# A change to a kernel

A Trainium2 kernel in Tile. Each change is traced through the code before it is run; then its result is given, and at the end why.

## The inputs

From the reference program:

~~~python
kernel_name = 'mk_flamingo_gated_d2_seqx_r8_573f72'
~~~

The reference program's inputs, by name, type and shape:

~~~text
x: float32 [8, 128, 512]
ctx_4096: float32 [8, 128, 512]
mask_BxSxS2_bk0: bool [8, 128, 128]
g_xattn: float32 [2]
g_ffn: float32 [2]
L0_xattn_position_bias: float32 [32, 128, 128]
L0_xattn_ln_weight: float32 [512]
L0_xattn_w_q: float32 [4096, 512]
L0_xattn_w_k: float32 [4096, 512]
L0_xattn_w_v: float32 [4096, 512]
L0_xattn_w_out: float32 [512, 4096]
L0_ffn_qweight: int32 [64, 512]
L0_ffn_qzeros: int32 [4, 64]
L0_ffn_scales: float32 [4, 512]
L0_ffn_bias: float32 [512]
L1_xattn_Wq_w: float32 [512, 512]
L1_xattn_Wq_b: float32 [512]
L1_xattn_Wk_w: float32 [512, 512]
L1_xattn_Wk_b: float32 [512]
L1_xattn_fn_w: float32 [512]
L1_xattn_qn_w: float32 [512]
L1_xattn_kn_w: float32 [512]
L1_ffn_base_W: float32 [512, 512]
L1_ffn_base_b: float32 [512]
L1_ffn_router_W: float32 [15, 512]
L1_ffn_router_b: float32 [15]
L1_ffn_A: float32 [8, 16, 512]
L1_ffn_B: float32 [8, 512, 16]
L1_ffn_expert_map: int32 [15]
~~~

## The kernel

This version passes the check below.

~~~python
from contextlib import ExitStack
import concourse.bass as bass
import concourse.tile as tile
from concourse import mybir
from concourse.masks import make_identity
from concourse._compat import with_exitstack
F32 = mybir.dt.float32
F32R = mybir.dt.float32r
I32 = mybir.dt.int32
U8 = mybir.dt.uint8
AF = mybir.ActivationFunctionType
ALU = mybir.AluOpType
AX = mybir.AxisListType
P = 128
NB = 8
D = 512
NDC = D // P
H = 32
NP = H // 2
NU = 2 * H
HALF = NB // 2
NR = 15
NE = 8
RANK = 16
MASKED = 1e30
BANKS = {"mm": 3, "sc": 2, "tp": 1, "av": 2}
RAWS = 4
VS = 10
ATS = 5
TAGS = {"s": 3, "raw": RAWS, "at": ATS, "wo": 8, "v": VS, "pr": 4, "sel": 4, "k": 1, "q": 1, "pT": 2}
def pipeline(chains):
    chains, running = list(chains), []
    while chains or running:
        if chains:
            running.append(chains.pop(0))
        left = []
        for c in running:
            try:
                next(c)
                left.append(c)
            except StopIteration:
                pass
        running = left
@with_exitstack
def kernel_body(
    ctx: ExitStack,
    tc: tile.TileContext,
    x: bass.AP,
    cx: bass.AP,
    ctxT: bass.AP,
    mask: bass.AP,
    g_xattn: bass.AP,
    g_ffn: bass.AP,
    pbias: bass.AP,
    ln_w: bass.AP,
    wq: bass.AP,
    wk: bass.AP,
    wv: bass.AP,
    wo: bass.AP,
    qweight: bass.AP,
    qzeros: bass.AP,
    scales: bass.AP,
    f0_bias: bass.AP,
    wq1: bass.AP,
    bq1: bass.AP,
    wk1: bass.AP,
    bk1: bass.AP,
    fn_w: bass.AP,
    fn_wp: bass.AP,
    qn_wp: bass.AP,
    kn_wp: bass.AP,
    base_w: bass.AP,
    base_b: bass.AP,
    router_w: bass.AP,
    router_b: bass.AP,
    lora_a: bass.AP,
    lora_b: bass.AP,
    expert_map: bass.AP,
    out: bass.AP,
):
    nc = tc.nc
    sb = ctx.enter_context(tc.tile_pool(name="sb", bufs=1))
    small = ctx.enter_context(tc.tile_pool(name="small", bufs=3))
    psum = ctx.enter_context(tc.tile_pool(name="psum", bufs=1, space=bass.MemoryType.PSUM))
    def keep(shape, name, dtype=F32):
        return sb.tile(shape, dtype, tag=name, name=name)
    def slot(shape, tag, name, bufs, dtype=F32):
        return sb.tile(shape, dtype, tag=tag, name=name, bufs=bufs)
    def ptile(shape, tag, name):
        return psum.tile(shape, F32, tag=tag, name=name, bufs=BANKS[tag])
    def wide(t):
        return t.bitcast(F32)
    def split(high, low, src, low_engine=None):
        nc.scalar.copy(high, src)
        (low_engine or nc.vector).tensor_tensor(low, src, wide(high), ALU.subtract)
    def product(out, terms, start=True, stop=True):
        n = len(terms)
        for i, ((lh, ll), (rh, rl)) in enumerate(terms):
            first, last = start and i == 0, stop and i == n - 1
            nc.tensor.matmul(out, lhsT=lh, rhs=rh, start=first, stop=False)
            nc.tensor.matmul(out, lhsT=lh, rhs=rl, start=False, stop=False)
            nc.tensor.matmul(out, lhsT=ll, rhs=rh, start=False, stop=last)
    raws = {}
    def load(key, src):
        t = slot([P, D], "raw", f"raw_{key}", RAWS)
        nc.sync.dma_start(out=t, in_=src)
        raws[key] = t
    def split_weight(key, tag, bufs, low_engine=None):
        t = raws.pop(key)
        high = slot([P, D], tag, f"{key}_h", bufs, F32R)
        low = slot([P, D], tag, f"{key}_l", bufs, F32R)
        split(high, low, t, low_engine or nc.gpsimd)
        return high, low
    wkqs, wvs, wos, biases = {}, {}, {}, {}
    def plan(u):
        p, r = divmod(u, 4)
        if r % 2 == 0:
            h = u // 2 + 1
            return [("wk", h, wk[:, h]), ("wq", h, wq[:, h])] if h < H else []
        if r == 1:
            if p + 1 == NP:
                return []
            return [(f"wv{j}", p + 1, wv[:, p + 1, 2 * j : 2 * j + 2]) for j in range(2)]
        return [("wo", 2 * p + j, wo[:, 2 * p + j]) for j in range(2)]
    def load_unit(u):
        if u < NU:
            for kind, i, src in plan(u):
                load(f"{kind}_{i}", src)
    def split_unit(u):
        for kind, i, _ in plan(u):
            key = f"{kind}_{i}"
            if kind in ("wk", "wq"):
                wkqs[kind, i] = split_weight(key, "wkq", 8)
            elif kind == "wo":
                wos[i] = split_weight(key, "wo", 8)
            else:
                wvs[i, int(kind[2])] = split_weight(key, "wv", 8)
    def load_bias(g):
        if g < H // 4:
            t = slot([P, 4, P], "bias", f"bias_{g}", 2)
            nc.sync.dma_start(out=t, in_=pbias[:, g * 4 : (g + 1) * 4])
            biases[g] = t
    cxT = [slot([P, 2, NDC, HALF * P], "cx", f"cxT{i}", 2, F32R) for i in range(2)]
    xqT = [slot([P, 2, NDC, HALF * P], "xq", f"xqT{i}", 2, F32R) for i in range(2)]
    cx_raw = {}
    def load_ctx(half):
        for dc in range(NDC):
            t = slot([P, HALF * P], "v", f"cxraw{half}{dc}", VS)
            nc.sync.dma_start(out=t, in_=ctxT[:, dc, half * HALF * P : (half + 1) * HALF * P])
            cx_raw[half, dc] = t
    def split_ctx(half):
        for dc in range(NDC):
            split(
                cxT[half][:, 0, dc, :], cxT[half][:, 1, dc, :], cx_raw.pop((half, dc)),
                nc.vector if dc % 2 == 0 else nc.gpsimd,
            )
    load("wk_0", wk[:, 0])
    load_ctx(0)
    for j in range(2):
        load(f"wv{j}_0", wv[:, 0, 2 * j : 2 * j + 2])
    xs = [keep([P, D], f"x{b}") for b in range(NB)]
    for b in range(HALF):
        nc.sync.dma_start(out=xs[b], in_=x[b])
    load("wq_0", wq[:, 0])
    gates_in = keep([P, 4], "gates_in")
    nc.sync.dma_start(out=gates_in[:, 0:2], in_=g_xattn.partition_broadcast(P))
    nc.sync.dma_start(out=gates_in[:, 2:4], in_=g_ffn.partition_broadcast(P))
    lnw = keep([P, NDC], "lnw")
    nc.sync.dma_start(out=lnw, in_=ln_w)
    load_ctx(1)
    for b in range(HALF, NB):
        nc.sync.dma_start(out=xs[b], in_=x[b])
    mask_u8 = keep([P, NB, P], "mask_u8", U8)
    nc.sync.dma_start(out=mask_u8, in_=mask.rearrange("b q k -> q b k"))
    load_bias(0)
    ident = keep([P, P], "ident")
    make_identity(nc, ident)
    neghalf = keep([P, NB], "neghalf")
    nc.gpsimd.memset(neghalf, -0.5)
    tg = keep([P, 4], "tg")
    nc.scalar.activation(tg, gates_in, AF.Tanh)
    tgx0, tgx1, tgf0, tgf1 = (tg[:, i : i + 1] for i in range(4))
    def inverse_root(dst, ss, eps):
        nc.gpsimd.tensor_scalar(ss, ss, 1.0 / D, eps, ALU.mult, ALU.add)
        rsqrt(dst, ss)
    def rsqrt(dst, src):
        nc.gpsimd.tensor_tensor(dst, src, neghalf[:, : src.shape[1]], ALU.pow)
    def over_free(w, n=P):
        return w.unsqueeze(2).to_broadcast([P, NDC, n])
    wkqs["wk", 0] = split_weight("wk_0", "wkq", 8)
    split_ctx(0)
    for j in range(2):
        wvs[0, j] = split_weight(f"wv{j}_0", "wv", 8)
    def prep(half):
        bs = range(half * HALF, (half + 1) * HALF)
        mv = small.tile([P, HALF, 2], F32, tag="mv", name=f"mv_{half}")
        for j, b in enumerate(bs):
            st = small.tile([P, 6], F32, tag="st", name=f"st_{b}")
            nc.vector.bn_stats(st, xs[b])
            nc.vector.bn_aggr(mv[:, j, :], st)
        var = mv[:, :, 1]
        ve, r1, ms, r2 = (
            small.tile([P, HALF], F32, tag=n, name=f"{n}_{half}") for n in ("ve", "r1", "ms", "r2")
        )
        nc.vector.tensor_scalar_add(ve, var, 1e-5)
        rsqrt(r1, ve)
        nc.vector.tensor_tensor(ms, var, r1, ALU.mult)
        nc.vector.tensor_tensor(ms, ms, r1, ALU.mult)
        nc.vector.tensor_scalar_add(ms, ms, 1e-5)
        rsqrt(r2, ms)
        for j, b in enumerate(bs):
            h0 = slot([P, D], "s", f"h0_{b}", 3)
            nc.vector.tensor_scalar(
                h0, xs[b], mv[:, j, 0:1], r1[:, j : j + 1], ALU.subtract, ALU.mult
            )
            xq_b = slot([P, D], "t", f"xq_{b}", 1)
            nc.scalar.activation(xq_b, h0, AF.Copy, scale=r2[:, j : j + 1])
            nc.vector.scalar_tensor_tensor(xs[b], h0, tgx0, xs[b], ALU.mult, ALU.add)
            tp = ptile([P, NDC, P], "tp", f"tpx_{b}")
            for dc in range(NDC):
                nc.tensor.transpose(tp[:, dc, :], xq_b[:, bass.ts(dc, P)], ident)
            xw = slot([P, NDC, P], "at", f"xw_{b}", ATS)
            nc.vector.tensor_tensor(xw, tp, over_free(lnw), ALU.mult)
            cols = bass.ts(j, P)
            split(xqT[half][:, 0, :, cols], xqT[half][:, 1, :, cols], xw, nc.gpsimd)
    mneg = keep([P, NB, P], "mneg")
    anykey = keep([P, NB], "anykey")
    def prep_mask():
        nc.vector.tensor_scalar(mneg, mask_u8, -1.0, MASKED, ALU.add, ALU.mult)
        nc.vector.tensor_reduce(anykey, mask_u8, AX.X, ALU.max)
    vs, attns, probs, scored = {}, {}, {}, {}
    def project_v(p, b):
        half, j = divmod(b, HALF)
        ps = ptile([P, 2, 2 * P], "mm", f"psv_{p}_{b}")
        for n in range(2):
            cols = bass.ts(j + n, P)
            product(
                ps[:, n, :],
                [
                    (
                        tuple(cxT[half][:, i, dc, cols] for i in range(2)),
                        tuple(w[:, bass.ts(dc % 2, 2 * P)] for w in wvs[p, dc // 2]),
                    )
                    for dc in range(NDC)
                ],
            )
        vh = slot([P, 2, 2 * P], "v", f"vh_{p}_{b}", VS, F32R)
        vl = slot([P, 2, 2 * P], "v", f"vl_{p}_{b}", VS, F32R)
        split(vh, vl, ps)
        for i in range(2):
            vs[p, b + i] = vh[:, i, :], vl[:, i, :]
    def project(u, what, between=None):
        h, half = divmod(u, 2)
        wh, wl = wkqs[f"w{what}", h]
        src = (xqT if what == "q" else cxT)[half]
        ps = ptile([P, HALF * P], "mm", f"ps{what}_{u}")
        terms = [
            ((wh[:, bass.ts(dc, P)], wl[:, bass.ts(dc, P)]), (src[:, 0, dc, :], src[:, 1, dc, :]))
            for dc in range(NDC)
        ]
        product(ps, terms[:2], stop=False)
        if between is not None:
            between()
        product(ps, terms[2:], start=False)
        t = slot([P, HALF, 2, P], what, f"{what}_{u}", 1, F32R)
        split(t[:, :, 0, :], t[:, :, 1, :], ps.rearrange("p (b t) -> p b t", b=HALF))
        return t
    def add_masks(u):
        h, half = divmod(u, 2)
        s = slot([P, HALF, P], "s", f"s_{u}", 3)
        nc.gpsimd.tensor_tensor(
            s,
            mneg[:, half * HALF : (half + 1) * HALF, :],
            biases[h // 4][:, h % 4, :].unsqueeze(1).to_broadcast([P, HALF, P]),
            ALU.add,
        )
        return s
    def both(out, lhs, rhs):
        for i in range(2):
            nc.tensor.matmul(out, lhsT=lhs[i], rhs=rhs, start=(i == 0), stop=(i == 1))
    def scores(u, q, k, s):
        half = u % 2
        bs = slice(half * HALF, (half + 1) * HALF)
        for i in range(2):
            ps = ptile([P, 2, 2, P], "sc", f"sc_{u}_{i}")
            for j in range(2):
                b = 2 * i + j
                both(ps[:, j], (q[:, b, 0, :], q[:, b, 1, :]), k[:, b].rearrange("p i t -> p (i t)"))
            for part in range(2):
                two = s[:, 2 * i : 2 * i + 2, :]
                nc.vector.tensor_tensor(two, ps[:, :, part, :], two, ALU.add)
        nm = small.tile([P, HALF], F32, tag="nm", name=f"nm_{u}")
        nc.vector.tensor_reduce(nm, s, AX.X, ALU.max, negate=True)
        sm = small.tile([P, HALF], F32, tag="sm", name=f"sm_{u}")
        for j in range(HALF):
            nc.scalar.activation(
                s[:, j, :], s[:, j, :], AF.Exp, bias=nm[:, j : j + 1], accum_out=sm[:, j : j + 1]
            )
        rs = small.tile([P, HALF], F32, tag="rs", name=f"rs_{u}")
        nc.vector.reciprocal(rs, sm)
        nc.vector.tensor_tensor(rs, rs, anykey[:, bs], ALU.mult)
        nc.vector.tensor_tensor(s, s, rs.unsqueeze(2).to_broadcast([P, HALF, P]), ALU.mult)
        probs[u] = s
    def transpose_probs(u):
        s = probs.pop(u)
        tp = ptile([P, HALF, P], "tp", f"tpp_{u}")
        for j in range(HALF):
            nc.tensor.transpose(tp[:, j, :], s[:, j, :], ident)
        t = slot([P, HALF, 2, P], "pT", f"pT_{u}", 2, F32R)
        split(t[:, :, 0, :], t[:, :, 1, :], tp)
        probs[u] = t
    def attend(u):
        h, half = divmod(u, 2)
        pT = probs.pop(u)
        cols = bass.ts(h % 2, P)
        a = slot([P, 2, HALF, P], "at", f"a_{u}", ATS, F32R)
        ah, al = a[:, 0], a[:, 1]
        t = slot([P, HALF, P], "t", f"t_{u}", 1)
        for i in range(2):
            two = slice(2 * i, 2 * i + 2)
            av = ptile([P, 2, 2, P], "av", f"av_{u}_{i}")
            for j in range(2):
                b = 2 * i + j
                vh, vl = vs[h // 2, half * HALF + b]
                both(av[:, j], (vh[:, cols], vl[:, cols]), pT[:, b].rearrange("p i t -> p (i t)"))
            nc.scalar.copy(ah[:, two], av[:, :, 0, :])
            nc.vector.tensor_tensor(t[:, two], av[:, :, 0, :], wide(ah[:, two]), ALU.subtract)
            nc.vector.tensor_tensor(al[:, two], av[:, :, 1, :], t[:, two], ALU.add)
        attns[h, half] = ah, al
    cols_all = keep([P, NB, 60], "cols")
    places = {}
    def col(name, b, n=1):
        if name not in places:
            places[name] = sum(m for _, m in places.values()), n
        at, n = places[name]
        assert at + n <= 60
        return cols_all[:, b, at : at + n]
    def add_to_x(b, ps, factor, then=None):
        out = {} if then is None else {"accum_out": col(f"sum{then}", b)}
        nc.vector.scalar_tensor_tensor(xs[b], ps, factor, xs[b], ALU.mult, ALU.add, **out)
    def project_out(p, b):
        half, j = divmod(b, HALF)
        ps = ptile([P, D], "mm", f"pso_{p}_{b}")
        product(
            ps,
            [
                (tuple(a[:, j, :] for a in attns[h, half]), wos[h])
                for h in (2 * p, 2 * p + 1)
            ],
        )
        add_to_x(b, ps, tgx0, "h1" if p == NP - 1 else None)
    def load_cx(b):
        t = slot([P, D], "cxb", f"cxb_{b}", 2)
        nc.sync.dma_start(out=t, in_=cx[b])
        return t
    def context_norms(b):
        t = load_cx(b)
        r = rcs[:, b : b + 1]
        nc.scalar.activation(t, t, AF.Square, accum_out=r)
        nc.vector.tensor_scalar(r, r, 1.0 / D, 1e-6, ALU.mult, ALU.add)
        rsqrt(r, r)
    def unpack_weights():
        qw = slot([P, D], "bias", "qw", 2, I32)
        sc = slot([P, D], "cxb", "scl", 2)
        qz = keep([P, 64], "qz", I32)
        for half in range(2):
            nc.sync.dma_start(out=qw[bass.ts(half, 64), :], in_=qweight)
            for g in range(4):
                rows = bass.ds(half * 64 + g * 16, 16)
                nc.sync.dma_start(out=qz[rows, :], in_=qzeros[g].partition_broadcast(16))
                nc.sync.dma_start(out=sc[rows, :], in_=scales[g].partition_broadcast(16))
        zi = slot([P, 64, 8], "raw", "zi", RAWS, I32)
        for j in range(8):
            nc.vector.tensor_scalar(
                zi[:, :, j], qz, 4 * j, 15, ALU.logical_shift_right, ALU.bitwise_and
            )
        zf = slot([P, D], "cxb", "zf", 2)
        nc.vector.tensor_scalar_add(zf, zi.rearrange("p c j -> p (c j)"), 1.0)
        parts = []
        for jj in range(NDC):
            wi = slot([P, D], "raw", f"wi_{jj}", RAWS, I32)
            for half in range(2):
                rows = bass.ts(half, 64)
                nc.vector.tensor_scalar(
                    wi[rows, :],
                    qw[rows, :],
                    4 * (4 * half + jj),
                    15,
                    ALU.logical_shift_right,
                    ALU.bitwise_and,
                )
            w = slot([P, D], "raw", f"wf_{jj}", RAWS)
            nc.vector.tensor_tensor(w, wi, zf, ALU.subtract)
            nc.gpsimd.tensor_tensor(w, w, sc, ALU.mult)
            high = slot([P, D], "wv", f"wfh{jj}", 8, F32R)
            low = slot([P, D], "wv", f"wfl{jj}", 8, F32R)
            split(high, low, w)
            parts.append((high, low))
        return parts
    rcs = keep([P, NB], "rcs")
    fnw_p, knw, qnw = (keep([P, NDC], n) for n in ("fnw_p", "knw", "qnw"))
    for t, src in ((fnw_p, fn_wp), (knw, kn_wp), (qnw, qn_wp)):
        nc.sync.dma_start(out=t, in_=src)
    load_unit(0)
    for u in range(NU + 1):
        p, r = divmod(u, 4)
        load_unit(u + 1)
        if u < NU:
            if u % 8 == 3:
                load_bias(u // 8 + 1)
            split_unit(u)
            k = project(u, "k")
        if p > 0:
            project_out(p - 1, 2 * r)
        if u == 0:
            project_v(0, 0)
            project_v(0, 2)
            prep(0)
            wkqs["wq", 0] = split_weight("wq_0", "wkq", 8)
            split_ctx(1)
        elif u == 1:
            project_v(0, 4)
            prep(1)
        elif u == 2:
            project_v(0, 6)
        elif r == 3 and p + 1 < NP:
            project_v(p + 1, 0)
        elif r < 3 and p < NP:
            project_v(p, 2 + 2 * r)
        turn = (lambda: transpose_probs(u - 1)) if u > 0 else None
        if u < NU:
            q = project(u, "q", turn)
        else:
            turn()
        if p > 0:
            project_out(p - 1, 2 * r + 1)
        if u == 0:
            prep_mask()
        if 8 <= u < 8 + NB:
            context_norms(u - 8)
        if u == NU - 5:
            w_ffn = unpack_weights()
        if u < NU:
            s = add_masks(u)
        if u > 0:
            attend(u - 1)
        if u < NU:
            scores(u, q, k, s)
    for b in range(2, NB):
        project_out(NP - 1, b)
    def load_row(name, src):
        t = slot([P, D], "v", name, VS)
        nc.sync.dma_start(out=t, in_=src.partition_broadcast(P))
        return t
    def load_small(shape, name, src, dtype=F32):
        t = keep(shape, name, dtype)
        nc.sync.dma_start(out=t, in_=src)
        return t
    bk = load_row("bk", bk1)
    bias0 = load_row("bias0", f0_bias)
    bq = load_row("bq", bq1)
    bb = load_row("bb", base_b)
    fnw = load_row("fnw", fn_w)
    def load_matrix(name, src, tag, scale=None, beside=None, low_engine=None):
        parts = []
        for dc in range(NDC):
            load(f"{name}{dc}", src[:, dc, :])
            t = raws.pop(f"{name}{dc}")
            n = D if beside is None else D + beside.shape[2]
            high = slot([P, n], tag, f"{name}h{dc}", 8, F32R)
            low = slot([P, n], tag, f"{name}l{dc}", 8, F32R)
            if scale is None:
                split(high[:, :D], low[:, :D], t, low_engine or nc.gpsimd)
            else:
                c = scale[:, dc : dc + 1]
                nc.scalar.activation(high, t, AF.Copy, scale=c)
                nc.vector.scalar_tensor_tensor(low, t, c, wide(high), ALU.mult, ALU.subtract)
            if beside is not None:
                split(high[:, D:], low[:, D:], beside[:, dc, :])
            parts.append((high, low))
        return parts
    wk1_p = load_matrix("wk1", wk1, "wkq", fnw_p)
    qkn = keep([P, NDC], "qkn")
    nc.vector.tensor_tensor(qkn, qnw, knw, ALU.mult)
    nc.vector.tensor_scalar(bias0, bias0, tgf0, None, ALU.mult)
    nc.vector.tensor_scalar(bb, bb, tgf1, None, ALU.mult)
    def transposed(b, name, src):
        tp = ptile([P, NDC, P], "av", f"tp{name}_{b}")
        for dc in range(NDC):
            nc.tensor.transpose(tp[:, dc, :], src[:, bass.ts(dc, P)], ident)
        return tp
    def work(b, name, tag, shape=(P, D), dtype=F32):
        return slot(list(shape), tag, f"{name}_{b}", TAGS[tag], dtype)
    def parts_of(b, name, src):
        t = work(b, name, "at", (P, NDC, 2, P), F32R)
        split(t[:, :, 0, :], t[:, :, 1, :], src)
        return t
    def layernorm(b, name, gate=None):
        negm = col(f"nm{name}", b)
        nc.scalar.mul(negm, col(f"sum{name}", b), -1.0 / D)
        t = work(b, name, "s")
        src, dst = xs[b], t
        if name == "h1":
            dst = t.rearrange("p (jj a r) -> p r a jj", jj=NDC, a=2)
            src = src.rearrange("p (r a jj) -> p r a jj", a=2, jj=NDC)
        nc.scalar.activation(dst, src, AF.Identity, bias=negm)
        ss = col(f"ss{name}", b)
        nc.scalar.activation(work(b, f"junk{name}", "k"), xs[b], AF.Square, bias=negm, accum_out=ss)
        yield
        r = col(f"r{name}", b)
        inverse_root(r, ss, 1e-5)
        rg = r
        if gate is not None:
            rg = col(f"rg{name}", b)
            nc.gpsimd.tensor_tensor(rg, r, gate, ALU.mult)
        tp = transposed(b, name, t)
        hT = parts_of(b, f"{name}T", tp)
        yield
        return hT, r, rg
    def add_row(b, row):
        for n in range(2):
            cols = bass.ts(n, D // 2)
            nc.gpsimd.tensor_tensor(xs[b][:, cols], xs[b][:, cols], row[:, cols], ALU.add)
    def dense(b, name, hT, ws):
        ps = ptile([P, D], "mm", f"ps{name}_{b}")
        product(ps, [((hT[:, dc, 0, :], hT[:, dc, 1, :]), ws[dc]) for dc in range(NDC)])
        return ps
    def inverse_rms(b, name, src):
        junk = work(b, f"junk{name}", "q")
        ss = col(f"ss{name}", b)
        nc.scalar.activation(junk, src, AF.Square, accum_out=ss)
        r = col(f"ir{name}", b)
        inverse_root(r, ss, 1e-6)
        return r
    kTs = [slot([P, NDC, HALF, 2, P], "xq", f"kT{i}", 2, F32R) for i in range(2)]
    fns = {}
    def keys(b):
        half, j = divmod(b, HALF)
        ps = ptile([P, D], "mm", f"psk_{b}")
        cols = bass.ts(j, P)
        product(
            ps,
            [
                (tuple(cxT[half][:, i, dc, cols] for i in range(2)), wk1_p[dc])
                for dc in range(NDC)
            ],
        )
        k = work(b, "k", "s")
        nc.vector.scalar_tensor_tensor(k, ps, rcs[:, b : b + 1], bk, ALU.mult, ALU.add)
        yield
        r2 = inverse_rms(b, "k", k)
        yield
        nc.scalar.activation(k, k, AF.Copy, scale=r2)
        yield
        tp = transposed(b, "k", k)
        kw = work(b, "kw", "pT", (P, NDC, P))
        nc.vector.tensor_tensor(kw, tp, over_free(qkn), ALU.mult)
        split(kTs[half][:, :, j, 0, :], kTs[half][:, :, j, 1, :], kw)
        yield
    def values(b):
        half, j = divmod(b, HALF)
        if j == 0:
            fns[half] = slot([P, 2, HALF, D], "cx", f"fn{half}", 2, F32R)
        t = load_cx(b)
        nc.vector.scalar_tensor_tensor(t, t, rcs[:, b : b + 1], fnw, ALU.mult, ALU.mult)
        split(fns[half][:, 0, j, :], fns[half][:, 1, j, :], t)
    def ffn0(b):
        hT, _, rg = yield from layernorm(b, "h1", tgf0)
        add_row(b, bias0)
        ps = dense(b, "f0", hT, w_ffn)
        add_to_x(b, ps, rg, "h2")
        yield
    def xattn1(b):
        half, j = divmod(b, HALF)
        hT, rh, _ = yield from layernorm(b, "h2")
        ps = dense(b, "q", hT, wq1_p)
        q = work(b, "q", "wo")
        nc.vector.scalar_tensor_tensor(q, ps, rh, bq, ALU.mult, ALU.add)
        r = inverse_rms(b, "q", q)
        nc.gpsimd.tensor_scalar_mul(r, r, float(D) ** -0.5)
        yield
        tp = transposed(b, "q", q)
        qT = parts_of(b, "qT", tp)
        yield
        sc = ptile([P, 2, P], "sc", f"s1_{b}")
        for n in range(2 * NDC):
            fc, i = divmod(n, 2)
            nc.tensor.matmul(
                sc.rearrange("p i t -> p (i t)"),
                lhsT=qT[:, fc, i, :],
                rhs=kTs[half][:, fc, j].rearrange("p i t -> p (i t)"),
                start=(n == 0),
                stop=(n == 2 * NDC - 1),
            )
        p = work(b, "p1", "wo", (P, P))
        nc.scalar.copy(p, sc[:, 0, :])
        nc.vector.tensor_tensor(p, sc[:, 1, :], p, ALU.add)
        nm = col("nm1", b)
        nc.vector.tensor_reduce(nm, p, AX.X, ALU.max, negate=True)
        nc.vector.tensor_tensor(nm, nm, r, ALU.mult)
        yield
        sm = col("sm1", b)
        nc.scalar.activation(p, p, AF.Exp, bias=nm, scale=r, accum_out=sm)
        rs = col("rs1", b)
        nc.vector.reciprocal(rs, sm)
        nc.vector.tensor_tensor(rs, rs, tgx1, ALU.mult)
        yield
        tp = ptile([P, P], "tp", f"tpp1_{b}")
        nc.tensor.transpose(tp, p, ident)
        pT = work(b, "pT1", "v", (P, 2, P), F32R)
        split(pT[:, 0, :], pT[:, 1, :], tp)
        yield
        av = ptile([P, D], "mm", f"av1_{b}")
        product(av, [((pT[:, 0, :], pT[:, 1, :]), (fns[half][:, 0, j, :], fns[half][:, 1, j, :]))])
        add_to_x(b, av, rs, "h3")
        yield
    NS = (D + NR + 1) // 2
    def ffn1(b):
        hT, rh, rg = yield from layernorm(b, "h3", tgf1)
        add_row(b, bb)
        pss = [ptile([P, NS], "mm", f"o{i}_{b}") for i in range(2)]
        for i in (1, 0):
            product(
                pss[i],
                [
                    (
                        (hT[:, dc, 0, :], hT[:, dc, 1, :]),
                        tuple(w[:, i * NS : (i + 1) * NS] for w in bw[dc]),
                    )
                    for dc in range(NDC)
                ],
            )
        pr = work(b, "pr", "pr", (P, 2, NR))
        p, left = pr[:, 0, :], pr[:, 1, :]
        nc.vector.scalar_tensor_tensor(
            p, pss[1][:, D - NS : D - NS + NR], rh, rb, ALU.mult, ALU.add
        )
        nm = col("nmr", b)
        nc.vector.tensor_reduce(nm, p, AX.X, ALU.max, negate=True)
        sm = col("smr", b)
        nc.scalar.activation(p, p, AF.Exp, bias=nm, accum_out=sm)
        o = work(b, "out", "raw")
        for i, n in ((1, D - NS), (0, NS)):
            cols = slice(i * NS, i * NS + n)
            nc.vector.scalar_tensor_tensor(
                o[:, cols], pss[i][:, :n], rg, xs[b][:, cols], ALU.mult, ALU.add
            )
        rs = col("rsr", b)
        nc.vector.reciprocal(rs, sm)
        nc.vector.tensor_tensor(rs, rs, rh, ALU.mult)
        nc.vector.tensor_scalar(p, p, rs, None, ALU.mult)
        top = col("top", b, 8)
        nc.vector.max(top, p)
        nc.vector.match_replace(left, top, p, -1.0)
        sel = work(b, "sel", "sel", (P, NR))
        nc.vector.scalar_tensor_tensor(sel, left, 0.0, p, ALU.is_lt, ALU.mult)
        hp = ptile([P, 2, P], "sc", f"la_{b}")
        for n in range(2 * NDC):
            dc, i = divmod(n, 2)
            nc.tensor.matmul(
                hp.rearrange("p i t -> p (i t)"),
                lhsT=la[:, i, dc, :],
                rhs=hT[:, dc].rearrange("p i t -> p (i t)"),
                start=(n == 0),
                stop=(n == 2 * NDC - 1),
            )
        hw = work(b, "hw", "wo", (P, P))
        nc.scalar.copy(hw, hp[:, 0, :])
        nc.vector.tensor_tensor(hw, hp[:, 1, :], hw, ALU.add)
        yield
        tp = ptile([P, P], "tp", f"tps_{b}")
        nc.tensor.transpose(tp[:NR], sel, ident)
        selT = work(b, "selT", "wo", (P, P))[:NR]
        nc.scalar.copy(selT, tp[:NR])
        yield
        we = ptile([P, P], "tp", f"we_{b}")
        nc.tensor.matmul(we, lhsT=onehot, rhs=selT, start=True, stop=True)
        nc.vector.scalar_tensor_tensor(hw, we, 2.0, hw, ALU.mult, ALU.mult)
        hws = work(b, "hws", "v", (P, 2, P), F32R)
        split(hws[:, 0, :], hws[:, 1, :], hw)
        yield
        ps = ptile([P, D], "mm", f"lb_{b}")
        product(ps, [((hws[:, 0, :], hws[:, 1, :]), (lb[:, 0, :], lb[:, 1, :]))])
        nc.vector.scalar_tensor_tensor(o, ps, tgf1, o, ALU.mult, ALU.add)
        nc.sync.dma_start(out=out[b], in_=o)
        yield
    pipeline(keys(b) for b in range(NB))
    pipeline(ffn0(b) for b in range(NB))
    wq1_p = load_matrix("wq1", wq1, "wkq", low_engine=nc.vector)
    for b in range(NB):
        values(b)
    rw_f = keep([P, NDC, NR + 1], "rw_f")
    nc.gpsimd.memset(rw_f, 0.0)
    nc.sync.dma_start(out=rw_f[:, :, :NR], in_=router_w)
    bw = load_matrix("bw", base_w, "wv", beside=rw_f)
    la_raw = slot([P, NDC, P], "wo", "la_raw", 8)
    nc.sync.dma_start(out=la_raw, in_=lora_a)
    la = slot([P, 2, NDC, P], "at", "la", ATS, F32R)
    split(la[:, 0], la[:, 1], la_raw, nc.gpsimd)
    lb_raw = slot([P, D], "wo", "lb_raw", 8)
    nc.sync.dma_start(out=lb_raw, in_=lora_b)
    lb = slot([P, 2, D], "at", "lb", ATS, F32R)
    split(lb[:, 0, :], lb[:, 1, :], lb_raw, nc.gpsimd)
    rb = keep([P, NR], "rb")
    nc.sync.dma_start(out=rb, in_=router_b.partition_broadcast(P))
    em_i = load_small([NR, 1], "em_i", expert_map.unsqueeze(1), I32)
    em_f = keep([NR, 1], "em_f")
    nc.vector.tensor_copy(em_f, em_i)
    e_i = work(0, "e_i", "wo", (P, NE, RANK), I32)[:NR]
    nc.gpsimd.iota(e_i, pattern=[[1, NE], [0, RANK]], base=0, channel_multiplier=0)
    onehot = keep([NR, NE * RANK], "onehot")
    nc.vector.tensor_copy(onehot, e_i.rearrange("n e r -> n (e r)"))
    nc.vector.tensor_scalar(onehot, onehot, em_f, None, ALU.is_equal)
    pipeline(xattn1(b) for b in range(NB))
    pipeline(ffn1(b) for b in range(NB))
def kernel(**inputs):
    import numpy as _np
    import concourse.bacc as _bacc
    import concourse.tile as _tile
    from concourse import mybir as _mybir
    from concourse.bass_utils import run_bass_kernel_spmd as _run
    a = {k: _np.asarray(v) for k, v in inputs.items()}
    def rows(w):
        return w.T.reshape(NDC, P, -1).transpose(1, 0, 2)
    def heads(w, n):
        return w.reshape(n, -1, NDC, P).transpose(3, 0, 2, 1)
    def column(v):
        return v.reshape(NDC, P).T
    cx = a["ctx_4096"]
    laid = {
        "x": a["x"],
        "cx": cx,
        "cxT": rows(cx.reshape(NB * P, D)),
        "mask": a["mask_BxSxS2_bk0"],
        "g_xattn": a["g_xattn"],
        "g_ffn": a["g_ffn"],
        "pbias": a["L0_xattn_position_bias"].transpose(1, 0, 2),
        "ln_w": column(a["L0_xattn_ln_weight"]),
        "wq": heads(a["L0_xattn_w_q"], H),
        "wk": heads(a["L0_xattn_w_k"], H),
        "wv": heads(a["L0_xattn_w_v"], NP),
        "wo": a["L0_xattn_w_out"].reshape(D, H, P).transpose(2, 1, 0),
        "qweight": a["L0_ffn_qweight"],
        "qzeros": a["L0_ffn_qzeros"],
        "scales": a["L0_ffn_scales"],
        "f0_bias": a["L0_ffn_bias"],
        "wq1": rows(a["L1_xattn_Wq_w"]),
        "bq1": a["L1_xattn_Wq_b"],
        "wk1": rows(a["L1_xattn_Wk_w"]),
        "bk1": a["L1_xattn_Wk_b"],
        "fn_w": a["L1_xattn_fn_w"],
        "fn_wp": column(a["L1_xattn_fn_w"]),
        "qn_wp": column(a["L1_xattn_qn_w"]),
        "kn_wp": column(a["L1_xattn_kn_w"]),
        "base_w": rows(a["L1_ffn_base_W"]),
        "base_b": a["L1_ffn_base_b"],
        "router_w": rows(a["L1_ffn_router_W"]),
        "router_b": a["L1_ffn_router_b"],
        "lora_a": rows(a["L1_ffn_A"].reshape(NE * RANK, D)),
        "lora_b": a["L1_ffn_B"].transpose(0, 2, 1).reshape(NE * RANK, D),
        "expert_map": a["L1_ffn_expert_map"],
    }
    nc = _bacc.Bacc("TRN2", target_bir_lowering=False, num_devices=1, dynamic_dma_scratch_size=1024)
    arrays, args = {}, []
    for name, v in laid.items():
        v = _np.ascontiguousarray(v)
        arrays[f"in_{name}_dram"] = v
        args.append(
            nc.dram_tensor(
                f"in_{name}_dram", v.shape, _mybir.dt.from_np(v.dtype), kind="ExternalInput"
            ).ap()
        )
    args.append(nc.dram_tensor("out_0_dram", (NB, P, D), F32, kind="ExternalOutput").ap())
    with _tile.TileContext(nc) as tc:
        kernel_body(tc, *args)
    r = _run(nc, [arrays], core_ids=[0])
    return r.results[0]["out_0_dram"]
~~~

## The check

Each version is built for the chip and then run in the instruction-level simulator with its race detector on. The run must end, and the outputs must be finite and agree with the reference within bounds. A version can fail by a data race, a semaphore race, a deadlock, NaN or inf, wrong values, a read of memory that it has not written, or a refusal by the build. The simulator fills memory that was never written with NaN and refuses most reads of bytes that still belong to an earlier tile. Tile gives a tile its slot at its first write; tiles of one tag take their slots in the order in which the code first writes them, while other ready work may be reordered; a deadlock over slots is found when the kernel is built.

## Change 1, to the kernel above

~~~diff
--- before.py
+++ after.py
@@ -402,14 +402,13 @@
     for t, src in ((fnw_p, fn_wp), (knw, kn_wp), (qnw, qn_wp)):
         nc.sync.dma_start(out=t, in_=src)
     load_unit(0)
-    for u in range(NU + 1):
+    for u in range(NU):
         p, r = divmod(u, 4)
         load_unit(u + 1)
-        if u < NU:
-            if u % 8 == 3:
-                load_bias(u // 8 + 1)
-            split_unit(u)
-            k = project(u, "k")
+        if u % 8 == 3:
+            load_bias(u // 8 + 1)
+        split_unit(u)
+        k = project(u, "k")
         if p > 0:
             project_out(p - 1, 2 * r)
         if u == 0:
@@ -425,13 +424,9 @@
             project_v(0, 6)
         elif r == 3 and p + 1 < NP:
             project_v(p + 1, 0)
-        elif r < 3 and p < NP:
+        elif r < 3:
             project_v(p, 2 + 2 * r)
-        turn = (lambda: transpose_probs(u - 1)) if u > 0 else None
-        if u < NU:
-            q = project(u, "q", turn)
-        else:
-            turn()
+        q = project(u, "q", (lambda: transpose_probs(u - 1)) if u > 0 else None)
         if p > 0:
             project_out(p - 1, 2 * r + 1)
         if u == 0:
@@ -440,14 +435,10 @@
             context_norms(u - 8)
         if u == NU - 5:
             w_ffn = unpack_weights()
-        if u < NU:
-            s = add_masks(u)
+        s = add_masks(u)
         if u > 0:
             attend(u - 1)
-        if u < NU:
-            scores(u, q, k, s)
-    for b in range(2, NB):
-        project_out(NP - 1, b)
+        scores(u, q, k, s)
     def load_row(name, src):
         t = slot([P, D], "v", name, VS)
         nc.sync.dma_start(out=t, in_=src.partition_broadcast(P))
@@ -479,7 +470,6 @@
                 split(high[:, D:], low[:, D:], beside[:, dc, :])
             parts.append((high, low))
         return parts
-    wk1_p = load_matrix("wk1", wk1, "wkq", fnw_p)
     qkn = keep([P, NDC], "qkn")
     nc.vector.tensor_tensor(qkn, qnw, knw, ALU.mult)
     nc.vector.tensor_scalar(bias0, bias0, tgf0, None, ALU.mult)
@@ -684,7 +674,16 @@
         nc.vector.scalar_tensor_tensor(o, ps, tgf1, o, ALU.mult, ALU.add)
         nc.sync.dma_start(out=out[b], in_=o)
         yield
-    pipeline(keys(b) for b in range(NB))
+    ks = [keys(b) for b in range(NB)]
+    for b in range(HALF):
+        project_out(NP - 1, b)
+    transpose_probs(NU - 1)
+    wk1_p = load_matrix("wk1", wk1, "wkq", fnw_p)
+    next(ks[0])
+    attend(NU - 1)
+    for b in range(HALF, NB):
+        project_out(NP - 1, b)
+    pipeline(ks)
     pipeline(ffn0(b) for b in range(NB))
     wq1_p = load_matrix("wq1", wq1, "wkq", low_engine=nc.vector)
     for b in range(NB):
~~~

### Trace

1. Hunks in order.
   - Hunk 1: the loop runs over `range(NU)`, u = 0..63, and the `u < NU` guard round `load_bias`, `split_unit` and `project(u, "k")` goes.
   - Hunk 2: `elif r < 3` loses `p < NP`. The `q` projection is unconditional and its lambda is inline (tags mm, tp, pT, q).
   - Hunk 3: the guards on `add_masks` and `scores` go, and so does the tail `project_out(NP - 1, b)` for b = 2..7.
   - Hunk 4: the early `load_matrix("wk1", ...)` goes (raw, wkq).
   - Hunk 5: a list `ks`, then output projections 0..3, `transpose_probs(63)`, the wk1 load, the first part of `keys(0)` (mm, s), `attend(63)` (av, at, t), projections 4..7, and `pipeline(ks)`.

2. Is any work of the old trip u = 64 lost? There p = 16 and r = 0, giving `load_unit(65)` (empty by `u < NU`), `project_out(15, 0)`, `transpose_probs(63)`, `project_out(15, 1)` and `attend(63)`. The old tail did b = 2..7. The new tail does b = 0..3, the transpose, `attend(63)` and b = 4..7. Each runs once. The other calls were off in that trip.

3. Loop guards for u ≤ 63: p ≤ 15, so `p < NP` was always true. At u = 0 the conditional still yields None. At u = 31 the lambda transposes 30. At u = 63 it transposes 62. The lambda is called inside `project` in the same trip, so a late read of `u` cannot pick up another value.

4. Do projections 0..3 have their operands before `attend(63)`? `half, j = divmod(b, HALF)` gives half 0, and they read `attns[30, 0]` and `attns[31, 0]`. Those come from `attend(60)` at u = 61 and `attend(62)` at u = 63. `wos[30]` and `wos[31]` come from plan(63), where r = 3, loaded at u = 62 and split at u = 63. Projections 4..7 read `attns[31, 1]`, written by `attend(63)` ahead of them in the code.

5. `load_row` now stands before the code of `attend(63)` and takes five slots of tag "v", which has ten. Could a row take a slot whose values are still wanted? Pair 15 wrote eight tiles: vh/vl for b = 0, 2, 4, 6 at u = 59..62. The last ten are therefore vh/vl_14_6 and those eight. In order, `bk` and `bias0` follow the 14_6 pair, `bq` and `bb` follow the 15_0 pair, and `fnw` follows vh_15_2. The 14_6 tiles were last read by `attend(59)`. The half 0 tiles of pair 15 were last read by `attend(62)`, traced at u = 63. `attend(63)` needs 15_4 and 15_6, four tiles; 4 + 5 = 9, within ten. No "v" tile is first written between the rows and `attend(63)`: `keys` uses none. There is no wait on a later instruction.

6. Tag "s", three slots. s_63 stays until `transpose_probs(63)`. k_0 is first written after that transpose in the code, and s_61 and s_62 have been consumed by their transposes. Through `pipeline(ks)`, generator 0 is one part ahead. Round 1 runs its part 2. Round 2 runs part 3 and k_1's first part. Round 3 transposes k_0 and starts k_2. Round 4 has k_1, k_2 and starts k_3. A middle round retires the oldest k by its transpose before the newest is written, leaving at most three live. This fits.

7. Tag "pT", two slots: pT_63 is written by `transpose_probs(63)` and popped by `attend(63)`. The first `kw` comes in part 4 of `keys(0)`, after `attend(63)`. No `kw` can be caught ahead of a pT_63 reader. Tag "tp", one bank: tpp_62 is read out by its `split` before tpp_63 is first written, and the next "tp" use is far later.

8. Tag "at", five slots. a_58 was last used by `project_out(14, 0..3)` at u = 60 and 61. Live at the end are at most a_60, a_61, a_62 and a_63, so four. Tag "t": t_62's readers precede t_63.

9. Tag "wkq", eight slots, all taken by wk1. The last old readers are `project(63, "k")` and `project(63, "q")`, both in the loop before the load. Raw: each wk1 part loads, is read by the scalar copy and the vector subtract, and frees. The wo_30 and wo_31 raws were split at u = 63. `unpack_weights` at u = 59 waits for pair 15's wv tiles, last read by `project_v(15, 6)` at u = 62; nothing moved ahead of that.

10. Does `keys(0)` find its names? The list of generators runs no body. `wk1_p` is bound before `next(ks[0])`. That part reads `cxT[0]`, `rcs` (filled at u = 8..15), `bk` (its DMA is traced earlier) and `wk1_p`, and writes psk_0 and k_0. It stops before `inverse_rms`, so tag "q" is untouched. kTs in "xq" is first written in part 4, after the last read of `xqT` at u = 63. `qkn` precedes too.

11. PSUM: mm has three banks, and pso_0..3, psk_0 and pso_4..7 each end in one vector read that needs nothing later. psk_0 opens and closes its own group in its own bank. The Trainium skill's PSUM page says a `first_mm` clears bits over the whole 2 KiB bank on the quadrants written; each tile here is 2 KiB, so no other open group shares its bank. av_63's banks are distinct from psk_0's.

12. Values and columns: `add_to_x` for p = 15 writes `sumh1` for all eight b before `ffn0`. The column names and total are unchanged, with `sumh1` placed first. `pipeline(ks)` resumes generator 0 at its second part and repeats nothing. Shapes, engines and space are unchanged.

13. Weighing: no fault was met. The riskiest new access is the five rows taking "v" slots while `attend(63)` still needs half 1's values. It closes by `VS = 10` against four live tiles plus five rows, and by `attend(62)` being the last reader of the slots reused. The forecast is a clean pass.

Verdict before the run: it passes the check (chance of passing: 94 in 100).

### Result

The version passed the check.

## Why change 1 passed

A near version deadlocked:

~~~text
DeadlockException: Deadlock detected!
Tile bias_2_1870 (needed by I-1871, InstDMACopy from kernel.py::141) is waiting for a slot of tag 'bias' of pool 'sb' (bufs=2); all of that tag's slots are held by bias_0_115, bias_1_733.
Tile vl_0_4_452 (needed by I-454, InstTensorTensor from kernel.py::95) is waiting for a slot of tag 'v' of pool 'sb' (bufs=10); all of that tag's slots are held by bb_162, bias0_158, bk_156, bq_160, fnw_164, vh_0_0_229, vh_0_2_258, vh_0_4_451, vl_0_0_230, vl_0_2_259.
[cut]
~~~

From that version to this one:

~~~diff
--- before.py
+++ after.py
@@ -402,4 +402,42 @@
     for t, src in ((fnw_p, fn_wp), (knw, kn_wp), (qnw, qn_wp)):
         nc.sync.dma_start(out=t, in_=src)
+    load_unit(0)
+    for u in range(NU):
+        p, r = divmod(u, 4)
+        load_unit(u + 1)
+        if u % 8 == 3:
+            load_bias(u // 8 + 1)
+        split_unit(u)
+        k = project(u, "k")
+        if p > 0:
+            project_out(p - 1, 2 * r)
+        if u == 0:
+            project_v(0, 0)
+            project_v(0, 2)
+            prep(0)
+            wkqs["wq", 0] = split_weight("wq_0", "wkq", 8)
+            split_ctx(1)
+        elif u == 1:
+            project_v(0, 4)
+            prep(1)
+        elif u == 2:
+            project_v(0, 6)
+        elif r == 3 and p + 1 < NP:
+            project_v(p + 1, 0)
+        elif r < 3:
+            project_v(p, 2 + 2 * r)
+        q = project(u, "q", (lambda: transpose_probs(u - 1)) if u > 0 else None)
+        if p > 0:
+            project_out(p - 1, 2 * r + 1)
+        if u == 0:
+            prep_mask()
+        if 8 <= u < 8 + NB:
+            context_norms(u - 8)
+        if u == NU - 5:
+            w_ffn = unpack_weights()
+        s = add_masks(u)
+        if u > 0:
+            attend(u - 1)
+        scores(u, q, k, s)
     def load_row(name, src):
         t = slot([P, D], "v", name, VS)
@@ -637,42 +675,4 @@
         nc.sync.dma_start(out=out[b], in_=o)
         yield
-    load_unit(0)
-    for u in range(NU):
-        p, r = divmod(u, 4)
-        load_unit(u + 1)
-        if u % 8 == 3:
-            load_bias(u // 8 + 1)
-        split_unit(u)
-        k = project(u, "k")
-        if p > 0:
-            project_out(p - 1, 2 * r)
-        if u == 0:
-            project_v(0, 0)
-            project_v(0, 2)
-            prep(0)
-            wkqs["wq", 0] = split_weight("wq_0", "wkq", 8)
-            split_ctx(1)
-        elif u == 1:
-            project_v(0, 4)
-            prep(1)
-        elif u == 2:
-            project_v(0, 6)
-        elif r == 3 and p + 1 < NP:
-            project_v(p + 1, 0)
-        elif r < 3:
-            project_v(p, 2 + 2 * r)
-        q = project(u, "q", (lambda: transpose_probs(u - 1)) if u > 0 else None)
-        if p > 0:
-            project_out(p - 1, 2 * r + 1)
-        if u == 0:
-            prep_mask()
-        if 8 <= u < 8 + NB:
-            context_norms(u - 8)
-        if u == NU - 5:
-            w_ffn = unpack_weights()
-        s = add_masks(u)
-        if u > 0:
-            attend(u - 1)
-        scores(u, q, k, s)
     ks = [keys(b) for b in range(NB)]
     for b in range(HALF):
~~~

The easiest place to break was tag "v" with `VS = 10`. `load_row` fills five slots with `bk`, `bias0`, `bq`, `bb` and `fnw`, and their last readers are in `keys`, `ffn0`, `xattn1`, `ffn1` and `values`. The change moves `attend(NU - 1)` behind those rows in the code, but the whole loop still stands before them. Only the half 1 values of pair 15 are then still needed: four tiles plus five rows make nine. The slots the rows reuse were last read by `attend` calls inside the loop, so no row waits for an instruction that waits for a row.

The near version put the loop after the row loads. Its message lists exactly those five rows and `vh_0_0`, `vl_0_0`, `vh_0_2`, `vl_0_2`, `vh_0_4` as the ten holders, with `vl_0_4` waiting. The values of pair 0 are freed only by later `attend` calls. `project_v(0, 4)` stands ahead even of `attend(0)`, and the rows are freed only after the loop. The `bias_2` wait is likely a consequence: `bias_0` and `bias_1` are held by a stalled loop.

The deciding rule, that slots of a tag are taken in the code's order of first writes and held until the last reader, comes from the stated check and the message.

On a chip. No chip run of this version is shown, and a pass in the simulator leaves that open.

The trace in hindsight. The forecast was right. Step 5 decided it: eight pair 15 tiles are written at u = 59..62, `attend(59)` is the last reader of the 14_6 pair, `attend(62)` of pair 15's half 0, and 4 + 5 = 9 of ten slots. These counts of steps 6 to 9 hold too: three live `k` tiles, `a_58` last read at u = 61, and eight "wkq" slots filled by wk1. The pass settles the slot doubts of steps 5 to 9 for the build and the early start of `keys(0)` in step 10 for the simulator. The near version's message confirms that the "v" tag was the right place to count.

To carry over. Check also that each reused slot's last reader stands ahead, or at least does not wait, directly or through other instructions, for the tile that takes the slot.
